# A change to a kernel

A Trainium2 kernel in raw Bass. Each change is traced through the code before it is run; then its result is given, and at the end why.

## The inputs

From the reference program:

~~~python
kernel_name = 'mk_adaln_ffn_d1_seqx_r8_5b58a1'
~~~

The reference program's inputs, by name, type and shape:

~~~text
x: float32 [32, 128, 128]
fside_BxS_0: float32 [32, 128]
itok_BxSxS_0_4: int32 [32, 128, 128]
fside_BxSxS_0: float32 [32, 128, 128]
cond_2048: float32 [32, 256]
mask_BxS_ff1: float32 [32, 128]
mask_BxS_ff0: float32 [32, 128]
L0_cond_init_mem: float32 [1, 128]
L0_cond_w_qin: float32 [128, 128]
L0_cond_b_qin: float32 [128]
L0_cond_w_pl: float32 [128, 128]
L0_cond_b_pl: float32 [128]
L0_cond_w_pc: float32 [128, 128]
L0_cond_b_pc: float32 [128]
L0_cond_w_q: float32 [128, 384]
L0_cond_b_q: float32 [128]
L0_cond_w_k: float32 [128, 384]
L0_cond_b_k: float32 [128]
L0_cond_w_v: float32 [128, 384]
L0_cond_b_v: float32 [128]
L0_cond_w_pk: float32 [128, 128]
L0_cond_b_pk: float32 [128]
L0_cond_w_pv: float32 [128, 128]
L0_cond_b_pv: float32 [128]
L0_cond_w_mu: float32 [128, 256]
L0_cond_b_mu: float32 [128]
L0_cond_w_cb: float32 [128, 256]
L0_cond_b_cb: float32 [128]
L0_ffn_gate_w: float32 [8, 128]
L0_ffn_w1: float32 [8, 128, 512]
L0_ffn_b1: float32 [8, 512]
L0_ffn_w2: float32 [8, 512, 128]
L0_ffn_b2: float32 [8, 128]
~~~

## The kernel

This version passes the check below. Parts that the changes do not touch are left out, as marked.

~~~python
import concourse.bass as bass
from concourse import mybir
from contextlib import ExitStack
B, N, D = 32, 128, 128
TOK = B * N
STEPS = 4
TYPES = 4
E, F = 8, 512
FC = F // 128
UG = 2
UNITS = 4
GROUPS = B // (UG * UNITS)
UT = UG * N
SG = 4
NT = TOK // 128
KTOP = 2
MT = -(-(KTOP * TOK // 128 + E - 1) // 8) * 8
ALPHA = 0.2
BIG = 9000000000000000.0
AC = 2 * TYPES
VW = D + AC
WNAMES = (["qinT"] + [f"qtT{t}" for t in range(STEPS)] + ["pkT", "pvT"] + ["k0", "k1", "k2", "q0", "q1", "q2"]
          + ["plT", "pcT", "v0T", "v1T", "v2T", "mu0T", "mu1T", "cb0T", "cb1T", "mu0", "mu1"])
SMALL = [("gateT", E), ("w1T", TYPES), ("w2T", TYPES), ("b_qt", STEPS)] + [
    (b, 1) for b in ("b_qin", "b_pl", "b_pc", "b_q", "b_k", "b_pk", "b_pv", "b_mu", "b_cb", "init")]
WOFF = {}
WCOLS = 0
# ... lines 28 to 30 left out
COMMAND_COLS = WOFF["k0"]
def build(nc, xT, x, mask, adj, fsT, wpack, bvrow, w1, b1, w2, b2, ident_d, bf_d, rcf_d, rcb_d, out):
    fp32, bf16, i32 = mybir.dt.float32, mybir.dt.bfloat16, mybir.dt.int32
    ALU = mybir.AluOpType
    ACT = mybir.ActivationFunctionType
    AX = mybir.AxisListType
    TB = STEPS * B
    ctx = ExitStack()
    with ctx:
        def sb(name, shape, dt=fp32):
            return ctx.enter_context(nc.sbuf_tensor(name, shape, dt))
        def sem(name):
            return ctx.enter_context(nc.semaphore(name))
        W = sb("W", [128, WCOLS])
        def w(name, width=D):
            return W[:, WOFF[name]:WOFF[name] + width]
# ... lines 47 to 50 left out
        BFC = 256 + UG * TYPES * 128 * 2
# ... lines 52 to 56 left out
        Q = sb("Q", [128, 3, TYPES])
# ... lines 58 to 69 left out
        KW = sb("KW", [128, TB, TYPES])
# ... lines 71 to 119 left out
        OC = 8
        lob = sb("lob", [128, NT * KTOP], bf16)
        hib = sb("hib", [128, NT * KTOP], bf16)
        ohl = [sb(f"ohl{j}", [128, OC, 128], bf16) for j in range(2)]
        ohh = [sb(f"ohh{j}", [128, OC, MT], bf16) for j in range(2)]
        ohr = [sb(f"ohr{j}", [128, OC, 2, MT], bf16) for j in range(2)]
        zero = sb("zero", [128, 2 * MT], bf16)
        slot = sb("slot", [128, MT])
        none = sb("none", [128, MT])
        rows = sb("rows", [128, MT // 4 + 2, 2, 4], i32)
        rows_c = [sb(f"rows_c{h}", [128, 2, 4], i32) for h in range(2)]
        rcf = sb("rcf", [128, 128 + 1 + E * E])
        rf_iota = rcf[:, 0:128]
        rf_place = rcf[:, 128:129]
        rf_tri = rcf[:, 129:].rearrange("p (a b) -> p a b", a=E)
        RB = 128 + 2 * NT * E + 2 * E + 1
        rcb = sb("rcb", [128, RB + 128 + NT * KTOP], bf16)
        rb_iota = rcb[:, RB:RB + 128]
        rb_num = rcb[:, RB + 128:]
        rc_tri = rcb[:, 0:128]
        rc_m = rcb[:, 128:128 + 2 * NT * E].rearrange("p (h c) -> p h c", h=2)
        rc_t = rcb[:, 128 + 2 * NT * E:128 + 2 * NT * E + 2 * E].rearrange("p (h c) -> p h c", h=2)
        rc_one = rcb[:, RB - 1:RB]
        xrow = [sb(f"xrow{i}", [128, UG, D]) for i in range(2)]
        w1s = sb("w1s", [128, E, F])
        w2s = sb("w2s", [128, E, FC, D])
        b1s = sb("b1s", [128, E * FC])
        b2s = sb("b2s", [128, E, D])
        xg = [sb(f"xg{j}", [128, D]) for j in range(4)]
        xt = [sb(f"xt{j}", [128, 128]) for j in range(2)]
        w1t = [sb(f"w1t{j}", [128, F]) for j in range(2)]
        hT = [sb(f"hT{j}", [128, F]) for j in range(2)]
        yb = [sb(f"yb{j}", [128, D]) for j in range(4)]
        KF = Kef[:, :, :, :].rearrange("p c b i -> p (c b i)")
        XW = SG * D
        xres = [(W[:, q * XW:(q + 1) * XW] if q < 5 else KF[:, (q - 5) * XW:(q - 4) * XW]).rearrange("p (b d) -> p b d", b=SG)
                for q in range(NT // SG)]
        YW = SG * KTOP * D
        w1f = w1s[:, :, :].rearrange("p e f -> p (e f)")
        w2f = w2s[:, :, :, :].rearrange("p e c d -> p (e c d)")
        yin = [(w1f[:, q * YW:(q + 1) * YW] if q < 4 else w2f[:, (q - 4) * YW:(q - 3) * YW]).rearrange(
            "p (b k d) -> p b k d", b=SG, k=KTOP) for q in range(NT // SG)]
        xm_s = nc.dram_tensor("xm_rows", [128, NT, D], fp32, kind="Internal").ap()
        xm_d = xm_s.rearrange("p t d -> (p t) d")
        y_s = nc.dram_tensor("expert_rows", [128, NT, KTOP, D], fp32, kind="Internal").ap()
        y_d = y_s.rearrange("p t k d -> (p t k) d")
        PS = [ctx.enter_context(nc.psum_tensor(f"ps{i}", [128, 512], fp32)) for i in range(8)]
        ps_pc, ps_v, ps_s, ps_pt, ps_msg, ps_mu, ps_x = PS[0], PS[1], PS[2:4], PS[4], PS[5], PS[6], PS[7]
        ps_act = ps_msg[:, :].bitcast(bf16)[:, 0:128]
        CC = TYPES * (1 + STEPS)
# ... lines 170 to 217 left out
        T = STEPS
        s_xs = [sem(f"rows_stored_{j}") for j in range(2)]
        s_gwork = sem("gate_steps")
        s_sel = sem("choices_ready")
        s_rp = sem("routing_product")
        s_cnt = sem("tile_counts_ready")
        s_te = sem("tile_experts_ready")
        s_oh = sem("one_hots_ready")
        s_ohp = sem("one_hots_read")
        s_ohh = sem("tile_one_hots_ready")
        s_ohg = sem("tile_one_hots_by_column_ready")
        s_oha = sem("tile_one_hots_by_place_ready")
        s_row = sem("index_row_copied")
        s_turn = sem("pool_turns")
        s_g = [sem(f"gathered_{j}") for j in range(4)]
        s_sc = [sem(f"scattered_{j}") for j in range(4)]
        s_xtp = sem("x_transposed")
        s_xt = sem("x_rows_ready")
        s_up = sem("up_product")
        s_w1t = sem("first_weights_ready")
        s_hr = sem("hidden_rows_ready")
        s_dn = sem("down_product")
        s_y = sem("result_ready")
        s_xr = sem("residual_loaded")
        s_yr = [sem(f"results_loaded_{q}") for q in range(NT // SG)]
        s_o1 = sem("first_choice_added")
        s_o2 = sem("second_choice_scaled")
        s_o = sem("output_ready")
        s_out = sem("stored")
        def rep(a, n, many):
            return a.unsqueeze(1).to_broadcast([128, many, n])
        def cols(a, c, n, many):
            return a[:, bass.ds(c, many)].unsqueeze(2).to_broadcast([128, many, n])
        def at(i):
            return slice(i, i + 1) if isinstance(i, int) else bass.ds(i, 1)
        def need(eng, semaphore, count):
            if not (isinstance(count, int) and count <= 0):
                eng.wait_ge(semaphore, count)
        def stages(eng, quarter):
            def group(p, first):
                for u in units:
                    quarter(u, p, 0, p * T * UNITS + u, True, u < 3 and not first, not first)
                with eng.Fori(1, T - 1) as t:
                    for u in units:
                        quarter(u, p, t, (p * T + t) * UNITS + u, False, False, False)
                for u in units:
                    quarter(u, p, T - 1, (p * T + T - 1) * UNITS + u, False, u == 3, False)
            group(0, True)
            with eng.Fori(1, GROUPS) as p:
                group(p, False)
            for u in units:
                quarter(u, GROUPS, 0, GROUPS * T * UNITS + u, False, u < 3, True)
        def entering(i):
            return not (isinstance(i, int) and i >= GROUPS * T * UNITS)
        def running(i, lag):
            return not isinstance(i, int) or 0 <= i - lag < GROUPS * T * UNITS
        def behind(u, p, t, lag):
            v = (u - lag) % UNITS
            if u >= lag:
                return v, p, t
            return (v, p - 1, T - 1) if isinstance(t, int) and t == 0 else (v, p, t - 1)
        def i_round(i, j):
            return (i - j % 4) // 4 + 1 if isinstance(i, int) else rounds[0] * 2 + 1 + j // 4
        rounds = [None]
        def tiles(eng, step, experts=False):
            def body(r, i, last):
                word = [Experts(eng, r)] if experts else []
                for j in range(8):
                    step(i + j, j, 8 - j if last else 16, *word)
            with eng.Fori(0, MT // 8 - 1) as k:
                rounds[0] = k
                body(k, k * 8, False)
            body(MT // 8 - 1, MT - 8, True)
        class Experts:
            def __init__(self, eng, r):
                self.eng, self.r, self.words = eng, r, []
            def read(self):
                self.words.append(self.eng.value_load(te[0:1, at(self.r + len(self.words))], min_val=0, max_val=E ** 8 - 1))
            def __call__(self, n):
                return (self.words[n // 8] >> (3 * (n % 8))) & (E - 1)
        block = ctx.enter_context(nc.Block())
        from_one = [s_xs, s_xt, s_hr, s_y]
        @block.sync
        def _(sp):
            for group in from_one:
                for one in group if isinstance(group, list) else [group]:
                    sp.sem_inc(one, 1)
            sp.sem_inc(s_dn, 2)
            sp.sem_inc(s_ohp, 2)
            for dst, src in ((W[:, 0:COMMAND_COLS], wpack[:, 0:COMMAND_COLS]), (fs[:, :], fsT)):
                sp.dma_start(dst, src).then_inc(s_w, 16)
            def load_x(u, tok):
                sp.dma_start(xs[u][:, :], xT[:, bass.ds(tok, UT)]).then_inc(s_x[u], 16)
            def load_edges(u, g):
                sp.dma_start(ad[u][:, :, :], adj[bass.ds(g, UG), :, :].rearrange("g i j -> i g j")).then_inc(s_x[u], 16)
            def load_mask(u, tok):
                sp.dma_start(mk[u][:, :], mask[bass.ds(tok, UT)].partition_broadcast(128)).then_inc(s_x[u], 16)
            sp.dma_start(W[:, COMMAND_COLS:], wpack[:, COMMAND_COLS:]).then_inc(s_w2, 16)
            for u in units:
                load_x(u, u * UT)
                load_mask(u, u * UT)
                if u == 0:
                    for dst, src in ((bv[:, :], bvrow.partition_broadcast(128)), (bfc[:, :], bf_d), (idr[:, :], ident_d)):
                        sp.dma_start(dst, src).then_inc(s_const, 16)
                load_edges(u, u * UG)
            with sp.Fori(1, GROUPS) as p:
                tok = [sp.snap((p * UNITS + u) * UT) for u in units]
                g = [sp.snap((p * UNITS + u) * UG) for u in units]
                used = [sp.snap(p * UNITS + u - 3) for u in units]
                masked = [sp.snap((p * T - 2) * UNITS + u + 1) for u in units]
                for u in units:
                    sp.wait_ge(s_cxp, used[u])
                    load_x(u, tok[u])
                    sp.wait_ge(s_eq, used[u])
                    load_edges(u, g[u])
                for u in units:
                    sp.wait_ge(s_mur, masked[u])
                    load_mask(u, tok[u])
            x_t = x.rearrange("(q g) n d -> q n g d", g=SG)
            out_t = out.rearrange("(q g) n d -> q n g d", g=SG)
            sp.wait_ge(s_grr, GROUPS * UNITS)
            sp.wait_ge(s_mur, GROUPS * T * UNITS)
            sp.wait_ge(s_pn, GROUPS * T * UNITS)
            for q in range(NT // SG):
                sp.dma_start(xres[q], x_t[q]).then_inc(s_xr, 16)
            for j in range(4):
                sp.wait_ge(s_sc[j], 16 * (MT // 4 + 1))
            for q in range(NT // SG):
                sp.dma_start(yin[q], y_s[:, q * SG:(q + 1) * SG, :, :]).then_inc(s_yr[q], 16)
            for q in range(NT // SG):
                sp.wait_ge(s_o, q + 1)
                sp.dma_start(out_t[q], xres[q]).then_inc(s_out, 16)
            sp.wait_ge(s_out, 16 * (NT // SG))
        @block.tensor
        def _(pe):
            def mm(o, l, r, start=True, stop=True, **k):
                return nc.tensor.matmul(o, l, r, start=start, stop=stop, **k)
            pe.wait_ge(s_w, 32)
            mm(PS[0][:, 0:B], w("qinT"), fs[:, :]).then_inc(s_pp, 1)
            pe.wait_ge(s_pv_, 1)
            for t in range(T):
                last = mm(PS[1][:, t * B:(t + 1) * B], w(f"qtT{t}"), qbase[:, :])
# ... lines 360 to 381 left out
            def local(u, p, i):
                k = p * UNITS + u
                pe.wait_ge(s_x[u], 48 * (p + 1))
                need(pe, s_vac, i)
                for b in range(UG):
                    o = ps_v[:, b * 256:b * 256 + D + CC]
                    xb = xs[u][:, b * N:(b + 1) * N]
                    mm(o[:, 0:D + TYPES], xb, v0q[:, :], stop=False, skip_group_check=True)
                    last = mm(o[:, D + TYPES:], xb, Kef[:, 0, bass.ds(k * UG + b, 1), :].rearrange("p b c -> p (b c)"),
                              start=False, skip_group_check=True)
                last.then_inc(s_lp, 1)
            def local_gate(u, p):
                k = p * UNITS + u
                need(pe, s_grr, k - 3)
                need(pe, s_cx, k)
                mm(ps_x[:, 0:UT], w("plT"), xs[u][:, :]).then_inc(s_plp, 1)
            def local_combined(u, p):
                pe.wait_ge(s_pl, p * UNITS + u + 1)
                mm(ps_x[:, 0:UT], w("cb0T"), xs[u][:, :]).then_inc(s_cxp, 1)
            def context(u, i):
                pe.wait_ge(s_mur, i - 3)
                need(pe, s_prod, i)
                mm(ps_pc[:, 0:UT], w("pcT"), xc[u][:, :]).then_inc(s_pc, 1)
            def values(u, p, i, new):
                pe.wait_ge(s_prod, i + 1)
                pe.wait_ge(s_wx, 3 * (i + 1))
                need(pe, s_vac, i)
                if new:
                    pe.wait_ge(s_xc0, p * UNITS + u + 1)
                    pe.wait_ge(s_lr, p * UNITS + u + 1)
                for b in range(UG):
                    o = ps_v[:, b * VW:(b + 1) * VW]
                    mm(o, xc[u][:, b * N:(b + 1) * N], wx[u][:, b, 0, :], stop=False)
                    last = mm(o, prod[u][:, b * N:(b + 1) * N], wx[u][:, b, 1, :], start=False)
                last.then_inc(s_vp, 1)
            def score_rows(u, i):
                pe.wait_ge(s_spl, i + 1)
                need(pe, s_mg, i - 2)
                need(pe, s_at, i)
                nc.tensor.transpose(ps_act, parts[u][:, :, :].rearrange("p b c -> p (b c)"), identb).then_inc(s_ap, 1)
            def edge_scores(v, pb, i, b):
                if b == 0:
                    pe.wait_ge(s_at, i + 1)
                    pe.wait_ge(s_eq, pb * UNITS + v + 1)
                need(pe, s_sm, UG * i + b - 1)
                o = ps_s[b]
                mm(o[:, :], acT[v][:, :], selA[:, b, :], stop=False)
                for r in range(TYPES):
                    mm(o[:, r * N:(r + 1) * N], selC[:, b, r, :], acT[v][:, :], start=False, stop=False)
                mm(o[:, :], negid, eqn[v][:, b, :, :].rearrange("p r j -> p (r j)"), start=False).then_inc(s_s, 1)
            def probs_T(v, i):
                need(pe, s_pt, i)
                pe.wait_ge(s_pn, i + 1)
                for b in range(UG):
                    last = nc.tensor.transpose(ps_pt[:, b * N:(b + 1) * N], pn[v][:, b, :], ident)
                last.then_inc(s_ptp, 1)
            def message(v, i):
                pe.wait_ge(s_pt, i + 1)
                need(pe, s_mg, i)
                pe.wait_ge(s_at, min(i + 3, GROUPS * T * UNITS) if isinstance(i, int) else i + 3)
                for b in range(UG):
                    last = mm(ps_msg[:, b * N:(b + 1) * N], vac[v][:, b, 0:D], pT[v][:, b, :])
                last.then_inc(s_mp, 1)
            def update_context(v, i, last):
                need(pe, s_mur, i)
                mm(ps_mu[:, 0:UT], cmT[:, 0, :] if last else w("mu0T"), xc[v][:, :], stop=False)
            def update_message(v, i, last):
                pe.wait_ge(s_mg, i + 1)
                mm(ps_mu[:, 0:UT], cmT[:, 1, :] if last else w("mu1T"), msg[v][:, :, :].rearrange("p b i -> p (b i)"),
                   start=False).then_inc(s_mu, 1)
            def gate_and_rows(v, f, i):
                pe.wait_ge(s_mur, i + 1)
                pe.wait_ge(s_cx, min(f + UNITS, GROUPS * UNITS) if isinstance(f, int) else f + UNITS)
                for b in range(UG):
                    mm(ps_x[:, b * E:(b + 1) * E], xm[v][:, b * N:(b + 1) * N], w("gateT", E))
                for b in range(UG):
                    last = nc.tensor.transpose(ps_x[:, (b + 1) * 128:(b + 2) * 128], xm[v][:, b * N:(b + 1) * N], ident)
                last.then_inc(s_gr, 1)
# ... lines 460 to 474 left out
                    context(u, i)
                if running(i, 3):
                    message(vd, i - 3)
                if running(i, 1):
                    edge_scores(vb, pb, i - 1, 0)
                if new:
                    local_combined(u, p)
                if entering(i):
                    values(u, p, i, new)
                if running(i, 3):
                    update_message(vd, i - 3, last)
                if running(i, 1):
                    edge_scores(vb, pb, i - 1, 1)
            stages(pe, quarter)
            pe.wait_ge(s_fw, 32)
            pe.wait_ge(s_sc[1], 16)
            pe.wait_ge(s_sel, 1)
            flat = selb[:, :, :].rearrange("p t e -> p (t e)")
            for h in range(2):
                last = mm(PS[0][:, h:h + 1], flat[:, h * 128:(h + 1) * 128], rc_one)
            last.then_inc(s_rp, 1)
            pe.wait_ge(s_cnt, 1)
            mm(PS[1][:, 0:NT * E], rc_tri, flat, stop=False)
            for h in range(2):
                mm(PS[1][:, 0:NT * E], cntb[:, h:h + 1].to_broadcast([128, 128]), rc_m[:, h, :], start=False, stop=h == 1)
            for h in range(2):
                last = mm(PS[2][:, 0:E], cntb[:, h:h + 1].to_broadcast([128, 128]), rc_t[:, h, :], start=h == 0, stop=h == 1)
            last.then_inc(s_rp, 1)
            slots = PS[3][:, 0:2 * MT]
            mm(slots, zero[:, 0:128], zero[:, :], stop=False, skip_group_check=True)
            with pe.Fori(0, NT * KTOP // (2 * OC)) as k:
                for h in range(2):
                    pe.wait_ge(s_oh, k * 2 + h + 1)
                    pe.wait_ge(s_oha, k * 2 + h + 1)
                    pe.wait_ge(s_ohg, k * 2 + h + 1)
                    for c in range(OC):
                        last = mm(slots, ohl[h][:, c, :], ohr[h][:, c, :, :].rearrange("p a m -> p (a m)"),
                                  start=False, stop=False, skip_group_check=True)
                    last.then_inc(s_ohp, 1)
            mm(slots, zero[:, 0:128], zero[:, :], start=False, skip_group_check=True).then_inc(s_rp, 1)
            def x_transpose(i, j):
                pe.wait_ge(s_g[j % 4], i_round(i, j) * 16)
                pe.wait_ge(s_xt, i + 1)
                nc.tensor.transpose(PS[6][:, 0:128], xg[j % 4][:, :], ident).then_inc(s_xtp, 1)
            def up(i, j):
                pe.wait_ge(s_xt, i + 2)
                need(pe, s_hr, i)
                pe.wait_ge(s_w1t, i + 1)
                for c in range(FC):
                    last = mm(PS[j % 2][:, c * 128:(c + 1) * 128], w1t[j % 2][:, c * 128:(c + 1) * 128], xt[j % 2][:, :])
                last.then_inc(s_up, 1)
            def down(i, j, e):
                pe.wait_ge(s_hr, i + 2)
                pe.wait_ge(s_y, i + 1)
                for c in range(FC):
                    last = mm(PS[4 + j % 2][:, 0:D], hT[j % 2][:, c * 128:(c + 1) * 128],
                              w2s[:, bass.ds(e, 1), c, :].rearrange("p e f -> p (e f)"), start=c == 0, stop=c == FC - 1)
                last.then_inc(s_dn, 1)
# ... lines 533 to 539 left out
            def step(i, j, left, expert):
                if left > 2:
                    up(i + 2, j + 2)
                if left > 3:
                    x_transpose(i + 3, j + 3)
                if j == 0:
                    expert.read()
                down(i, j, expert(j))
            tiles(pe, step, experts=True)
        @block.scalar
        def _(act):
            def actv(o, i, f, **k):
                return nc.scalar.activation(o, i, f, **k)
            act.wait_ge(s_warm, 1)
            actv(warm[:, :], warm[:, :], ACT.Exp)
            act.wait_ge(s_q, 2)
            actv(qb_e[:, :], qb_e[:, :], ACT.Exp).then_inc(s_pe_, 1)
            act.wait_ge(s_pp, 2)
            for t in range(T):
                last = actv(cmd[:, t * B:(t + 1) * B], PS[1][:, t * B:(t + 1) * B], ACT.Identity, bias=W[:, WOFF["b_qt"] + t:WOFF["b_qt"] + t + 1])
            last.then_inc(s_pe_, 1)
            act.wait_ge(s_x[UNITS - 1], 48)
            for dst, src in ((w1s[:, :, :], w1), (w2s[:, :, :, :], w2)):
                act.dma_start(dst, src).then_inc(s_fw, 16)
            act.wait_ge(s_pp, 9)
            actv(Kef[:, 2, :, :].rearrange("p b (t i) -> p b t i", t=T),
                 PS[5][:, :].rearrange("p (t b i) -> p b t i", t=T, b=B), ACT.Copy).then_inc(s_kc, 1)
            def quarter(u, p, t, i, new, last, old):
# ... lines 568 to 570 left out
                if running(i, 3):
                    act.wait_ge(s_ptp, i - 2)
                    actv(pT[vd][:, :, :], ps_pt[:, 0:UT].rearrange("p (b i) -> p b i", b=UG), ACT.Copy).then_inc(s_pt, 1)
                if old:
                    f = (p - 1) * UNITS + u
                    act.wait_ge(s_gr, f + 1)
                    actv(lg[:, bass.ds(f * UG, UG), :], ps_x[:, 0:UG * E].rearrange("p (b e) -> p b e", b=UG), ACT.Copy)
                    act.wait_ge(s_xs[u % 2], 16 * ((p - 1) * 2 + u // 2) + 1)
                    actv(xrow[u % 2][:, :, :], ps_x[:, 128:128 + UT].rearrange("p (b d) -> p b d", b=UG), ACT.Copy).then_inc(s_grr, 1)
                if running(i, 1):
                    act.wait_ge(s_ap, i)
                    actv(acT[vb][:, :], ps_act, ACT.Copy).then_inc(s_at, 1)
                if new:
                    act.wait_ge(s_plp, p * UNITS + u + 1)
                    actv(pl[u][:, :], ps_x[:, 0:UT], ACT.Identity, bias=w("b_pl", 1)).then_inc(s_pl, 1)
                if running(i, 3):
                    act.wait_ge(s_mp, i - 2)
                    for b in range(UG):
                        one = actv(msg[vd][:, b, :], ps_msg[:, b * N:(b + 1) * N], ACT.Copy,
                                   scale=cv[:, at(td * B + (pd * UNITS + vd) * UG + b)])
                    one.then_inc(s_mg, 1)
                if running(i, 2):
                    act.wait_ge(s_lk, i - 1)
                    for b in range(UG):
                        actv(pr[vc][:, b, :], pr[vc][:, b, :], ACT.Exp, bias=nm[vc][:, b:b + 1],
                             accum_out=rs[vc][:, b:b + 1]).then_inc(s_ex, 1)
                if new:
                    act.wait_ge(s_cxp, p * UNITS + u + 1)
                    actv(cbx[u][:, :], ps_x[:, 0:UT], ACT.Identity, bias=b_cm[:, :]).then_inc(s_cx, 1)
                if old:
                    act.wait_ge(s_grr, f + 1)
                    act.dma_start(xm_s[:, bass.ds(f * UG, UG), :], xrow[u % 2][:, :, :]).then_inc(s_xs[u % 2], 16)
            stages(act, quarter)
            act.wait_ge(s_gx, 1)
            actv(g1[:, :, :], g1[:, :, :], ACT.Exp).then_inc(s_exg, 1)
            with act.Fori(0, NT * KTOP // (2 * OC)) as k:
                for h in range(2):
                    act.wait_ge(s_ohh, k * 2 + h + 1)
                    actv(ohr[h][:, :, 0, :], ohh[h][:, :, :], ACT.Copy, scale=rf_place).then_inc(s_oha, 1)
            def x_out(i, j):
                act.wait_ge(s_xtp, i + 1)
                actv(xt[j % 2][:, :], PS[6][:, 0:128], ACT.Copy).then_inc(s_xt, 1)
            def hidden(i, j, e):
                act.wait_ge(s_up, i + 1)
                act.wait_ge(s_dn, i + 1)
                for c in range(FC):
                    last = actv(hT[j % 2][:, c * 128:(c + 1) * 128], PS[j % 2][:, c * 128:(c + 1) * 128], ACT.Relu,
                                bias=b1s[:, bass.ds(e * FC + c, 1)])
                last.then_inc(s_hr, 1)
            act.wait_ge(s_te, 1)
            act.wait_ge(s_sc[2], 16)
            first = Experts(act, 0)
            first.read()
            x_out(0, 0)
            x_out(1, 1)
            hidden(0, 0, first(0))
            x_out(2, 2)
            hidden(1, 1, first(1))
            def step(i, j, left, expert):
                if left > 3:
                    x_out(i + 3, j + 3)
                if j == 0 or j == 5 and left > 8:
                    expert.read()
                if left > 2:
                    hidden(i + 2, j + 2, expert(j + 2))
            tiles(act, step, experts=True)
            for q in range(NT // SG):
                act.wait_ge(s_yr[q], 16)
                for b in range(SG):
                    t = q * SG + b
                    last = actv(yin[q][:, b, 1, :], yin[q][:, b, 1, :], ACT.Copy, scale=gk[:, t:t + 1, 1])
                last.then_inc(s_o2, 1)
        @block.gpsimd
        def _(pool):
            g = nc.gpsimd
            pool.wait_ge(s_x[UNITS - 1], 48)
            for j, (dst, src) in enumerate(((rcf[:, :], rcf_d), (rcb[:, :], rcb_d),
                                            (b1s[:, :], b1), (b2s[:, :, :], b2.partition_broadcast(128)))):
                g.dma_start(dst, src).then_inc(s_sc[j], 16)
            pool.wait_ge(s_pv_, 4)
            pool.wait_ge(s_kc, 1)
            def step_weights(u, p, t, i, new):
                need(pool, s_vp, i - 3)
                need(pool, s_vac, i - 3)
                if new:
                    pool.wait_ge(s_lr, p * UNITS + u + 1)
                pool.sem_inc(s_turn, 1)
                g.tensor_copy(loc[u][:, :, D + TYPES:].unsqueeze(2), locC[u][:, :, at(t), :]).then_inc(s_wx, 1)
                for c in range(2):
                    g.tensor_copy(wx[u][:, :, c, D + TYPES:],
                                  Kef[:, c + 1, bass.ds((p * UNITS + u) * UG, UG), bass.ds(t * TYPES, TYPES)]).then_inc(s_wx, 1)
            def quarter(u, p, t, i, new, last, old):
                vc, _, _ = behind(u, p, t, 2)
                if entering(i):
                    step_weights(u, p, t, i, new)
                if running(i, 2):
                    pool.wait_ge(s_ri, i - 1)
                    g.tensor_tensor(pn[vc][:, :, :], pr[vc][:, :, :], ri[vc][:, :].unsqueeze(2).to_broadcast([128, UG, N]),
                                    ALU.mult).then_inc(s_pn, 1)
            stages(pool, quarter)
            with pool.Fori(0, NT * KTOP // (2 * OC)) as k:
                for h in range(2):
                    q = k * 2 + h
                    pool.wait_ge(s_ohh, q + 1)
                    g.tensor_tensor(ohr[h][:, :, 1, :], ohh[h][:, :, :], cols(rb_num, q * OC, MT, OC), ALU.mult).then_inc(s_ohg, 1)
            def next_rows(r):
                pool.wait_ge(s_row, r + 1)
                pool.sem_inc(s_turn, 1)
            def gather(h, j):
                g.indirect_dma_start(xg[j][:, :], None, xm_d,
                                     bass.IndirectOffsetOnAxis(ap=rows_c[h][:, 1, j:j + 1], axis=0)).then_inc(s_g[j], 16)
            def scatter(i, h, j):
                pool.wait_ge(s_y, i + 2)
                pool.sem_inc(s_turn, 1)
                g.indirect_dma_start(y_d, bass.IndirectOffsetOnAxis(ap=rows_c[h][:, 0, j:j + 1], axis=0), yb[j][:, :], None,
                                     bounds_check=KTOP * TOK - 1, oob_is_err=False).then_inc(s_sc[j], 16)
            for j in range(2):
                pool.wait_ge(s_xs[j], 8 * GROUPS * UNITS + 1)
            next_rows(0)
            for j in range(4):
                gather(0, j)
            next_rows(1)
            for j in range(4):
                pool.wait_ge(s_xtp, j + 1)
                pool.sem_inc(s_turn, 1)
                gather(1, j)
            def round4(r, h, more):
                next_rows(r)
                for j in range(4):
                    if more:
                        pool.wait_ge(s_xtp, (r - 1) * 4 + j + 1)
                        pool.sem_inc(s_turn, 1)
                        gather(h, j)
                    scatter((r - 2) * 4 + j, h, j)
            with pool.Fori(1, MT // 8) as k:
                round4(k * 2, 0, True)
                round4(k * 2 + 1, 1, True)
            round4(MT // 4, 0, False)
            round4(MT // 4 + 1, 1, False)
        @block.vector
        def _(dve):
# ... lines 712 to 716 left out
            dve.wait_ge(s_pp, 1)
            v.tensor_scalar(qb_r[:, :], PS[0][:, 0:B], w("b_qin", 1), 0.0, ALU.add, ALU.max).then_inc(s_q, 1)
            v.tensor_scalar(qb_e[:, :], PS[0][:, 0:B], w("b_qin", 1), 0.0, ALU.add, ALU.min).then_inc(s_q, 1)
            dve.wait_ge(s_pe_, 1)
            dve.wait_ge(s_q, 2)
            v.scalar_tensor_tensor(qbase[:, :], qb_e[:, :], -1.0, qb_r[:, :], ALU.add, ALU.add).then_inc(s_pv_, 1)
            dve.wait_ge(s_w2, 16)
            for u in units:
# ... lines 725 to 728 left out
            dve.wait_ge(s_pp, 3)
            v.tensor_scalar(ck[:, :], PS[2][:, 0:TB], w("b_pk", 1), None, ALU.add).then_inc(s_cvr, 1)
            dve.wait_ge(s_cvr, 1)
            for i in range(TYPES):
                last = v.tensor_scalar(KW[:, :, i], ck[:, :], W[:, WOFF["w2T"] + i:WOFF["w2T"] + i + 1], None, ALU.mult)
            last.then_inc(s_pv_, 1)
            v.tensor_scalar(cv[:, :], PS[2][:, TB:2 * TB], w("b_pv", 1), None, ALU.add).then_inc(s_cvr, 1)
            dve.wait_ge(s_pp, 4)
            v.tensor_copy(Q[:, :, :], PS[6][:, 0:3 * TYPES].rearrange("p (c i) -> p c i", c=3)).then_inc(s_cvr, 1)
# ... lines 738 to 743 left out
            def key_vectors(c):
                return v.tensor_copy(Kef[:, c, :, :].rearrange("p b (t i) -> p b t i", t=T),
                                     PS[3 + c][:, :].rearrange("p (t b i) -> p b t i", t=T, b=B))
# ... lines 747 to 759 left out
            def start_unit(u, p, i):
                dve.wait_ge(s_x[u], 48 * (p + 1))
                need(dve, s_mu, i - 3)
                v.tensor_scalar(xc[u][:, :], mk[u][:, :], w("init", 1), None, ALU.mult).then_inc(s_xc0, 1)
            def edge_mask(u, i, r):
                if r == 0:
                    need(dve, s_s, UG * (i - 3))
                one = v.tensor_scalar(eqn[u][:, :, r, :], ad[u][:, :, :], r + 1, None, ALU.not_equal)
                if r == TYPES - 1:
                    one.then_inc(s_eq, 1)
            def local(u, p, i):
                k = p * UNITS + u
                dve.wait_ge(s_lp, k + 1)
                need(dve, s_wx, 3 * (i - 3))
                o = ps_v[:, :].rearrange("p (g c) -> p g c", g=UG)
                v.tensor_tensor(loc[u][:, :, 0:D], o[:, :, 0:D], bv[:, :].unsqueeze(1).to_broadcast([128, UG, D]), ALU.add)
                v.tensor_tensor(loc[u][:, :, D:D + TYPES], o[:, :, D:D + TYPES],
                                bcst[:, 0:TYPES].unsqueeze(1).to_broadcast([128, UG, TYPES]), ALU.add)
                v.tensor_tensor(locC[u][:, :, :, :].rearrange("p b t i -> p b (t i)"), o[:, :, D + TYPES:D + CC],
                                bcst[:, TYPES:].rearrange("p (b c) -> p b c", b=B)[:, bass.ds(k * UG, UG), :], ALU.add).then_inc(s_lr, 1)
            def edge_max(v_, i, b):
                dve.wait_ge(s_s, UG * i + b + 1)
                v.tensor_reduce(sc[v_][:, b, :], ps_s[b][:, :].rearrange("p (r j) -> p j r", r=TYPES),
                                AX.X, ALU.max).then_inc(s_sm, 1)
            def quarter(u, p, t, i, new, last, old):
# ... lines 785 to 793 left out
                if new:
                    v.tensor_scalar(prod[u][:, :], mk[u][:, :], pc0[:, :], w("b_pc", 1), ALU.mult, ALU.add).then_inc(s_pr0, 1)
                    dve.wait_ge(s_pr0, p * UNITS + u + 1)
                    dve.wait_ge(s_pl, p * UNITS + u + 1)
                    v.tensor_tensor(prod[u][:, :], prod[u][:, :], pl[u][:, :], ALU.mult).then_inc(s_prod, 1)
                elif entering(i):
                    dve.wait_ge(s_pc, (p * (T - 1) + t - 1) * UNITS + u + 1)
                    v.scalar_tensor_tensor(prod[u][:, :], ps_pc[:, 0:UT], w("b_pc", 1), pl[u][:, :], ALU.add, ALU.mult).then_inc(s_prod, 1)
                if running(i, 2):
                    dve.wait_ge(s_le, i - 1)
# ... lines 804 to 809 left out
                if entering(i):
                    dve.wait_ge(s_vp, i + 1)
                    v.tensor_tensor(vac[u][:, :, :], ps_v[:, 0:UG * VW].rearrange("p (g c) -> p g c", g=UG),
                                    loc[u][:, :, :], ALU.add).then_inc(s_vac, 1)
                    score = vac[u][:, :, D:]
                    if new:
# ... lines 816 to 818 left out
                if last:
                    dve.wait_ge(s_mu, i - 2)
                    dve.wait_ge(s_cx, pd * UNITS + vd + 1)
                    v.tensor_tensor(xm[vd][:, :], ps_mu[:, 0:UT], cbx[vd][:, :], ALU.add).then_inc(s_mur, 1)
                elif running(i, 3):
                    dve.wait_ge(s_mu, i - 2)
                    v.scalar_tensor_tensor(xc[vd][:, :], ps_mu[:, 0:UT], w("b_mu", 1), mk[vd][:, :], ALU.add, ALU.mult).then_inc(s_mur, 1)
                if entering(i):
                    if new:
# ... lines 828 to 834 left out
                    if new:
                        edge_mask(u, i, 3)
                    dve.wait_ge(s_st, 3 * i + 3)
                    v.tensor_tensor(parts[u][:, 0:UG, 2 * AC:3 * AC], rest[u][:, :, :], parts[u][:, 0:UG, AC:2 * AC], ALU.subtract).then_inc(s_spl, 1)
                if running(i, 1):
                    edge_max(vb, i - 1, 1)
            stages(dve, quarter)
            def bc(a):
                return a[:, :].unsqueeze(2).to_broadcast([128, NT, E])
            rk = rank[:, :].unsqueeze(1).to_broadcast([128, NT, E])
            steps = [0]
            def link(ins):
                ins.then_inc(s_gwork, 1)
                steps[0] += 1
                dve.wait_ge(s_gwork, steps[0])
            for j in range(4):
                dve.wait_ge(s_sc[j], 16)
            dve.wait_ge(s_grr, GROUPS * UNITS)
            link(v.tensor_reduce(gm[:, :], lg[:, :, :], AX.X, ALU.max))
            v.tensor_tensor(g1[:, :, :], lg[:, :, :], bc(gm), ALU.subtract).then_inc(s_gx, 1)
            dve.wait_ge(s_exg, 1)
            link(v.tensor_reduce(gm[:, :], g1[:, :, :], AX.X, ALU.add))
            link(v.reciprocal(gm[:, :], gm[:, :]))
            link(v.tensor_tensor(g1[:, :, :], g1[:, :, :], bc(gm), ALU.mult))
            def pick(prob, sel, k):
                link(v.tensor_reduce(gk[:, :, k], prob[:, :, :], AX.X, ALU.max))
                link(v.tensor_tensor(g3[:, :, :], prob[:, :, :], gk[:, :, k:k + 1].to_broadcast([128, NT, E]), ALU.is_equal))
                link(v.tensor_tensor(g3[:, :, :], g3[:, :, :], rk, ALU.mult))
                link(v.tensor_reduce(gm[:, :], g3[:, :, :], AX.X, ALU.max))
                link(v.tensor_tensor(sel[:, :, :], g3[:, :, :], bc(gm), ALU.is_equal))
            pick(g1, sel1, 0)
            link(v.scalar_tensor_tensor(g2[:, :, :], sel1[:, :, :], -2.0, g1[:, :, :], ALU.mult, ALU.add))
            pick(g2, sel2, 1)
            v.tensor_tensor(selb[:, :, :], sel1[:, :, :], sel2[:, :, :], ALU.add).then_inc(s_sel, 1)
            dve.wait_ge(s_rp, 1)
            v.memset(zero[:, :], 0.0)
            v.tensor_copy(cntb[:, :], PS[0][:, 0:2]).then_inc(s_cnt, 1)
            dve.wait_ge(s_rp, 2)
            link(v.tensor_scalar(ti[:, :], PS[2][:, 0:E], 127.0, None, ALU.add))
            link(v.tensor_scalar(ti[:, :], ti[:, :], 7, None, ALU.arith_shift_right))
            link(v.tensor_copy(tf[:, :], ti[:, :]))
            link(v.tensor_tensor(t88[:, :, :], rf_tri[:, :, :], tf[:, :].unsqueeze(1).to_broadcast([128, E, E]), ALU.mult))
            link(v.tensor_reduce(tb[:, :], t88[:, :, :], AX.X, ALU.add))
            link(v.scalar_tensor_tensor(g2[:, :, :], tb[:, :].unsqueeze(1).to_broadcast([128, NT, E]), 128.0,
                                        PS[1][:, 0:NT * E].rearrange("p (t e) -> p t e", e=E), ALU.mult, ALU.add))
            for k, sel in enumerate((sel1, sel2)):
                link(v.tensor_tensor(g3[:, :, :], sel[:, :, :], g2[:, :, :], ALU.mult))
                link(v.tensor_reduce(pos[:, :, k], g3[:, :, :], AX.X, ALU.add))
# ... lines 883 to 887 left out
            with dve.Fori(0, NT * KTOP // (2 * OC)) as k:
                for h in range(2):
                    q = k * 2 + h
                    dve.wait_ge(s_ohp, q + 1)
                    v.tensor_tensor(ohh[h][:, :, :], cols(hib, q * OC, MT, OC), rep(rb_iota[:, 0:MT], MT, OC), ALU.is_equal).then_inc(s_ohh, 1)
                    v.tensor_tensor(ohl[h][:, :, :], cols(lob, q * OC, 128, OC), rep(rb_iota, 128, OC), ALU.is_equal).then_inc(s_oh, 1)
            dve.wait_ge(s_rp, 3)
# ... lines 895 to 898 left out
            def by4(a):
                return a.rearrange("p (r j) -> p r j", j=4)
            v.memset(rows[:, 0:2, 0, :], 0)
            v.memset(rows[:, MT // 4:, 1, :], 0)
            v.tensor_tensor(rows[:, 2:, 0, :], by4(slot[:, :]), by4(none[:, :]), ALU.add)
            link(v.tensor_copy(rows[:, 0:MT // 4, 1, :], by4(slot[:, :])))
            link(v.tensor_scalar(rows[:, 0:MT // 4, 1, :], rows[:, 0:MT // 4, 1, :], 1, None, ALU.arith_shift_right))
            def copy_row(r, h):
                v.tensor_copy(rows_c[h][:, :, :], rows[:, at(r), :, :].rearrange("p r a j -> p (r a) j")).then_inc(s_row, 1)
            copy_row(0, 0)
            copy_row(1, 1)
            link(v.tensor_tensor(tge[:, :, :], rf_iota[0:1, 0:MT].unsqueeze(2).to_broadcast([1, MT, E - 1]),
                                 tb[0:1, 1:E].unsqueeze(1).to_broadcast([1, MT, E - 1]), ALU.is_ge))
            link(v.tensor_reduce(tef[:, :], tge[:, :, :], AX.X, ALU.add))
            link(v.tensor_copy(tep[:, :], tef[:, 7::8]))
            for n in range(6, -1, -1):
                link(v.scalar_tensor_tensor(tep[:, :], tep[:, :], float(E), tef[:, n::8], ALU.mult, ALU.add))
            v.tensor_copy(te[:, :], tep[:, :]).then_inc(s_te, 1)
            def first_weights(i, j, e):
                need(dve, s_up, i - 1)
                v.tensor_copy(w1t[j % 2][:, :], w1s[:, bass.ds(e, 1), :].rearrange("p e f -> p (e f)")).then_inc(s_w1t, 1)
            dve.wait_ge(s_te, 1)
            dve.wait_ge(s_fw, 32)
            first = Experts(dve, 0)
            first.read()
            for j in range(3):
                first_weights(j, j, first(j))
            def step(i, j, left, expert):
                if j == 0 or j == 5 and left > 8:
                    expert.read()
                if left > 3:
                    first_weights(i + 3, j + 3, expert(j + 3))
                if j % 4 == 0:
                    dve.wait_ge(s_xtp, min(i + 4, MT) if isinstance(i, int) else i + 4)
                    copy_row(i // 4 + 2 if isinstance(i, int) else rounds[0] * 2 + 2 + j // 4, j // 4)
                e = expert(j)
                dve.wait_ge(s_dn, i + 3)
                dve.wait_ge(s_sc[j % 4], i_round(i, j) * 16)
                v.tensor_tensor(yb[j % 4][:, :], PS[4 + j % 2][:, 0:D], b2s[:, bass.ds(e, 1), :].rearrange("p e f -> p (e f)"), ALU.add).then_inc(s_y, 1)
            tiles(dve, step, experts=True)
            dve.wait_ge(s_xr, 16 * (NT // SG))
            for q in range(NT // SG):
                dve.wait_ge(s_yr[q], 16)
                for b in range(SG):
                    t = q * SG + b
                    v.scalar_tensor_tensor(xres[q][:, b, :], yin[q][:, b, 0, :], gk[:, t:t + 1, 0], xres[q][:, b, :],
                                           ALU.mult, ALU.add).then_inc(s_o1, 1)
                dve.wait_ge(s_o1, (q + 1) * SG)
                dve.wait_ge(s_o2, q + 1)
                v.tensor_tensor(xres[q], xres[q], yin[q][:, :, 1, :], ALU.add).then_inc(s_o, 1)
def kernel(**inputs):
    import numpy as np
    import ml_dtypes
    import concourse.bacc as bacc
# ... lines 953 to 977 left out
    rcf = np.concatenate([np.tile(place, (128, 1)), place[:, None],
                          np.tile(np.tril(np.ones((E, E)), -1).reshape(1, -1), (128, 1))], 1).astype(np.float32)
# ... lines 980 to 982 left out
    rcb = np.concatenate([place[:, None] < place[None, :]] + [earlier[h * 128:(h + 1) * 128] for h in range(2)]
                         + [same[h * 128:(h + 1) * 128, :E] for h in range(2)] + [np.ones((128, 1)), np.tile(place, (128, 1)), np.tile(np.arange(NT * KTOP) + 1, (128, 1))], 1).astype(ml_dtypes.bfloat16)
    arrays = {
# ... lines 986 to 989 left out
        "ident_d": np.concatenate([eye, np.tile(np.arange(E, 0, -1, dtype=np.float32), (128, 1))], 1), "bf_d": consts,
# ... lines 991 to 994 left out
    for name, arr in list(arrays.items()):
        arrays[name] = arr = np.ascontiguousarray(arr)
        args[name] = nc.dram_tensor(name, arr.shape, mybir.dt.from_np(arr.dtype), kind="ExternalInput").ap()
    args["out"] = nc.dram_tensor("out", (B, N, D), mybir.dt.float32, kind="ExternalOutput").ap()
# ... lines 999 to 1001 left out
~~~

## The check

Each version is built for the chip and then run in the instruction-level simulator with its race detector on. The run must end, and the outputs must be finite and agree with the reference within bounds. A version can fail by a data race, a semaphore race, a deadlock, NaN or inf, wrong values, a read of memory that it has not written, or a refusal by the build. The simulator fills memory that was never written with NaN and refuses most reads of bytes that still belong to an earlier tile. The race detector takes semaphore waits and drains, with what follows from them, as order. Queue order serves between TensorE's matmuls and transposes, except in the row-tile case below; on another engine it does not order a compute instruction's write after an earlier compute instruction's read, whatever the distance. It also counts as data races, when nothing orders them, two engines on one PSUM bank and 32-partition quadrant, reads included; two matmuls from different row tiles of one tiling mode into one bank and quadrant; and two Pool instructions in which different Q7 cores both read or both write the same 16 partitions, the cores being counted from each operand's start partition. A wait on an engine's compute instruction covers its earlier compute instructions. Most reads of SBUF or PSUM bytes last written under another tensor's name are refused, padding included.

## Change 1, to the kernel above

~~~diff
--- before.py
+++ after.py
@@ -149,7 +149,7 @@
         xt = [sb(f"xt{j}", [128, 128]) for j in range(2)]
         w1t = [sb(f"w1t{j}", [128, F]) for j in range(2)]
         hT = [sb(f"hT{j}", [128, F]) for j in range(2)]
-        yb = [sb(f"yb{j}", [128, D]) for j in range(4)]
+        yb = [sb(f"yb{j}", [128, D]) for j in range(8)]
         KF = Kef[:, :, :, :].rearrange("p c b i -> p (c b i)")
         XW = SG * D
         xres = [(W[:, q * XW:(q + 1) * XW] if q < 5 else KF[:, (q - 5) * XW:(q - 4) * XW]).rearrange("p (b d) -> p b d", b=SG)
@@ -230,7 +230,7 @@
         s_row = sem("index_row_copied")
         s_turn = sem("pool_turns")
         s_g = [sem(f"gathered_{j}") for j in range(4)]
-        s_sc = [sem(f"scattered_{j}") for j in range(4)]
+        s_sc = [sem(f"scattered_{j}") for j in range(8)]
         s_xtp = sem("x_transposed")
         s_xt = sem("x_rows_ready")
         s_up = sem("up_product")
@@ -296,13 +296,14 @@
             def __call__(self, n):
                 return (self.words[n // 8] >> (3 * (n % 8))) & (E - 1)
         block = ctx.enter_context(nc.Block())
-        from_one = [s_xs, s_xt, s_hr, s_y]
+        from_one = [s_xs, s_xt, s_hr]
         @block.sync
         def _(sp):
             for group in from_one:
                 for one in group if isinstance(group, list) else [group]:
                     sp.sem_inc(one, 1)
             sp.sem_inc(s_dn, 2)
+            sp.sem_inc(s_y, 2)
             sp.sem_inc(s_ohp, 2)
             for dst, src in ((W[:, 0:COMMAND_COLS], wpack[:, 0:COMMAND_COLS]), (fs[:, :], fsT)):
                 sp.dma_start(dst, src).then_inc(s_w, 16)
@@ -340,8 +341,8 @@
             sp.wait_ge(s_pn, GROUPS * T * UNITS)
             for q in range(NT // SG):
                 sp.dma_start(xres[q], x_t[q]).then_inc(s_xr, 16)
-            for j in range(4):
-                sp.wait_ge(s_sc[j], 16 * (MT // 4 + 1))
+            for j in range(8):
+                sp.wait_ge(s_sc[j], 16 * (MT // 8 + 1))
             for q in range(NT // SG):
                 sp.dma_start(yin[q], y_s[:, q * SG:(q + 1) * SG, :, :]).then_inc(s_yr[q], 16)
             for q in range(NT // SG):
@@ -487,7 +488,7 @@
                     edge_scores(vb, pb, i - 1, 1)
             stages(pe, quarter)
             pe.wait_ge(s_fw, 32)
-            pe.wait_ge(s_sc[1], 16)
+            pe.wait_ge(s_sc[2], 16)
             pe.wait_ge(s_sel, 1)
             flat = selb[:, :, :].rearrange("p t e -> p (t e)")
             for h in range(2):
@@ -618,7 +619,8 @@
                                 bias=b1s[:, bass.ds(e * FC + c, 1)])
                 last.then_inc(s_hr, 1)
             act.wait_ge(s_te, 1)
-            act.wait_ge(s_sc[2], 16)
+            act.wait_ge(s_sc[4], 16)
+            act.wait_ge(s_sc[5], 16)
             first = Experts(act, 0)
             first.read()
             x_out(0, 0)
@@ -644,8 +646,12 @@
         def _(pool):
             g = nc.gpsimd
             pool.wait_ge(s_x[UNITS - 1], 48)
-            for j, (dst, src) in enumerate(((rcf[:, :], rcf_d), (rcb[:, :], rcb_d),
-                                            (b1s[:, :], b1), (b2s[:, :, :], b2.partition_broadcast(128)))):
+            h = E // 2
+            for j, (dst, src) in enumerate((
+                    (rcf[:, 0:128], rcf_d[:, 0:128]), (rcf[:, 128:], rcf_d[:, 128:]),
+                    (rcb[:, 0:RB], rcb_d[:, 0:RB]), (rcb[:, RB:], rcb_d[:, RB:]),
+                    (b1s[:, 0:h * FC], b1[:, 0:h * FC]), (b1s[:, h * FC:], b1[:, h * FC:]),
+                    (b2s[:, 0:h, :], b2[0:h, :].partition_broadcast(128)), (b2s[:, h:, :], b2[h:, :].partition_broadcast(128)))):
                 g.dma_start(dst, src).then_inc(s_sc[j], 16)
             pool.wait_ge(s_pv_, 4)
             pool.wait_ge(s_kc, 1)
@@ -680,10 +686,10 @@
                 g.indirect_dma_start(xg[j][:, :], None, xm_d,
                                      bass.IndirectOffsetOnAxis(ap=rows_c[h][:, 1, j:j + 1], axis=0)).then_inc(s_g[j], 16)
             def scatter(i, h, j):
-                pool.wait_ge(s_y, i + 2)
+                pool.wait_ge(s_y, i + 3)
                 pool.sem_inc(s_turn, 1)
-                g.indirect_dma_start(y_d, bass.IndirectOffsetOnAxis(ap=rows_c[h][:, 0, j:j + 1], axis=0), yb[j][:, :], None,
-                                     bounds_check=KTOP * TOK - 1, oob_is_err=False).then_inc(s_sc[j], 16)
+                g.indirect_dma_start(y_d, bass.IndirectOffsetOnAxis(ap=rows_c[h][:, 0, j:j + 1], axis=0), yb[h * 4 + j][:, :], None,
+                                     bounds_check=KTOP * TOK - 1, oob_is_err=False).then_inc(s_sc[h * 4 + j], 16)
             for j in range(2):
                 pool.wait_ge(s_xs[j], 8 * GROUPS * UNITS + 1)
             next_rows(0)
@@ -847,7 +853,7 @@
                 ins.then_inc(s_gwork, 1)
                 steps[0] += 1
                 dve.wait_ge(s_gwork, steps[0])
-            for j in range(4):
+            for j in range(8):
                 dve.wait_ge(s_sc[j], 16)
             dve.wait_ge(s_grr, GROUPS * UNITS)
             link(v.tensor_reduce(gm[:, :], lg[:, :, :], AX.X, ALU.max))
@@ -933,8 +939,8 @@
                     copy_row(i // 4 + 2 if isinstance(i, int) else rounds[0] * 2 + 2 + j // 4, j // 4)
                 e = expert(j)
                 dve.wait_ge(s_dn, i + 3)
-                dve.wait_ge(s_sc[j % 4], i_round(i, j) * 16)
-                v.tensor_tensor(yb[j % 4][:, :], PS[4 + j % 2][:, 0:D], b2s[:, bass.ds(e, 1), :].rearrange("p e f -> p (e f)"), ALU.add).then_inc(s_y, 1)
+                dve.wait_ge(s_sc[j], 16 * (i // 8 + 1 if isinstance(i, int) else rounds[0] + 1))
+                v.tensor_tensor(yb[j][:, :], PS[4 + j % 2][:, 0:D], b2s[:, bass.ds(e, 1), :].rearrange("p e f -> p (e f)"), ALU.add).then_inc(s_y, 1)
             tiles(dve, step, experts=True)
             dve.wait_ge(s_xr, 16 * (NT // SG))
             for q in range(NT // SG):
~~~

### Trace

1. The diff, hunk by hunk.
- `yb`: 4 buffers become 8, each [128, 128] fp32.
- `s_sc`: 4 semaphores become 8.
- `s_y` leaves `from_one`; `sp.sem_inc(s_y, 2)` replaces its start of 1.
- SP final wait: eight semaphores to `16 * (MT // 8 + 1)`.
- PE constant wait: `s_sc[1]` becomes `s_sc[2]`.
- ACT bias wait: `s_sc[2]` becomes `s_sc[4]` and `s_sc[5]`.
- Pool: four constant loads become eight half loads, one per `s_sc[j]`.
- `scatter`: waits `s_y` at `i + 3`, reads `yb[h * 4 + j]`, increments `s_sc[h * 4 + j]`.
- DVE routing: waits all eight constant semaphores.
- DVE result: waits `s_sc[j]` at a count per 8 tiles, writes `yb[j]`.

2. Sizes. TOK = 4096, so `KTOP * TOK // 128` = 64 and MT = 72. `tiles` makes 8 loop trips for tiles 0 to 63, then a static body for 64 to 71. The `yb` growth is 4 × 512 = 2048 bytes per partition; the total cannot be formed, because allocations are left out.

3. Do the split loads cover everything, and do the readers wait for the right half? `rcf` splits at 128 of 193 columns. `rcb` splits at RB = 128 + 512 + 16 + 1 = 657. `rc_tri`, `rc_m`, `rc_t` and `rc_one` all lie below column 657, so PE's wait on `s_sc[2]` covers them. `rf_place` sits at column 128 (load 1) and `rb_num` in load 3. Their ACT and Pool readers wait on `s_ohh`, which DVE raises after `for j in range(8): dve.wait_ge(s_sc[j], 16)`. `b1s` splits at 16 of 32 columns, loads 4 and 5, both waited for by ACT. `b2s` halves, loads 6 and 7, are covered by the DVE loop. The split at byte 1314 is a multiple of the bf16 size, which the Trainium skill (SBUF, operand start alignment) asks for. The local `h = E // 2` is shadowed by the parameters of `gather`, `scatter` and `round4`. These closures hold.

4. Can the new start of `s_y` let PE overwrite a result? `down(i)` waits `s_y >= i + 1`; less the 2 from SP, that is results 0 to i-2. `down(i)` writes PS[4 + i % 2], last read by result i-2. At i = 2, `s_y >= 3` means result 0 is read. At i = 71, 72 - 2 = 70 results, through 69. The overlap with result i-1 falls in the other bank. `scatter(i)` at `i + 3` means i + 1 results, so its own is written. Could DVE increments satisfy PE's first wait in place of SP's? Result 0 needs `down(0)`, which needs `s_y >= 1`, which only SP can supply. No semaphore race there.

5. Scatter slots. `scatter((r - 2) * 4 + j, h, j)` with h = r % 2 gives slot i % 8: round 2 handles tiles 0 to 3 in slots 0 to 3, and round 3 tiles 4 to 7 in slots 4 to 7. Result i waits for constant load plus i // 8 scatters. Result 7 needs `s_sc[7] >= 16`, result 8 needs `s_sc[0] >= 32`, so scatter 0 has finished reading `yb[0]`. Result 71 needs `s_sc[7] >= 144`, meaning scatter 63. SP waits for 160 = 1 load + 9 scatters. Scatter i + 8 follows result i + 8, which waited for scatter i, so two DMAs never share one count in flight. The `yb` reuse is sound.

6. Did the old, tighter `s_sc` wait order anything besides `yb`? Scatter also reads its indices: `ap=rows_c[h][:, 0, j:j + 1]`. There are still only two `rows_c`, and DVE rewrites them with `copy_row(i // 4 + 2 ..., j // 4)`, copying both the scatter row and the gather row. For the rewrite at step i, with r = i / 4 + 2, the former content served round r - 2: gathers i to i + 3 and scatters i - 8 to i - 5.

7. Old order at step 8, `copy_row(4, 0)`: result 7 earlier in DVE's stream waited `s_sc[3] >= 32`, so scatter 3 was complete, and results 4 to 6 likewise covered scatters 0 to 2. The index reads were closed by that.

8. New order at step 8. DVE has run results 0 to 7, with waits `s_sc[0..7] >= 16`, all met by constant loads. No scatter is covered. The only wait left before the copy is `dve.wait_ge(s_xtp, ...)` at 12, meaning tile 11's transpose, hence gather 11. Does gather 11 cover scatter 3? Round 2 on Pool issues gather 8, scatter 0, gather 9, scatter 1, gather 10, scatter 2, gather 11, scatter 3. Scatter 3 comes after gather 11, so nothing that follows from gather 11 includes it.

9. Is there another path from scatter 3 to this copy? `s_turn` is only incremented in the printed lines. Gather 12 would follow scatter 3, but DVE at step 8 needs transposes only to 11. `first_weights(11)` waits `s_up >= 10`, which is up to tile 9. The result wait on `s_dn` so far was 10, down of tile 7. None reaches a gather past 11. The partly omitted PE start (533 to 539) precedes its tile loop and cannot observe scatter 3 unless it waits on Pool; the printed waits give no such path.

10. So DVE's write of `rows_c[0][:, 0, 3]` and scatter 3's index read are unordered. A middle trip repeats it: step 36 rewrites `rows_c[1]`, last used by scatter 31, while result 35 waited only for scatter 27. The last copies recur in the static body: step 64 waits `s_xtp >= 68` and writes row 18 over indices of scatter 59, with results covered only through scatter 55. For scatters i - 8 to i - 6, Pool at least issued them before gather i + 3, yet the Trainium skill (DMA) says DMAs on one engine or queue are not ordered by issue alone, so these are weaker too.

11. Weighing. Loads, counts, PSUM banks and the final waits hold. The index rows kept a depth of two rounds while the results moved to eight slots, and the `s_sc` wait that protected the rows moved four tiles back. On some schedules scatter 3 could also use row 4's indices, which would misplace rows, but the missing order exists whatever the timing. The forecast is a data race on `rows_c` between the Pool scatter's index read and DVE's `copy_row`.

Verdict before the run: it fails with a data race (chance of passing: 8 in 100).

### Result

The version failed with a data race.

~~~text
RaceCondition: Single-core race (core 0)
WRITE(rows_c0) without proper synchronization with prior op READ(rows_c0) that updates scattered_3 to 32, but this WRITE only waited on scattered_3 >= 16.
Prior Instruction I-4563 :  PL DMACopy out=[dt.float32@expert_rows_set:[[128, 8192], [1, 128]]] in=[dt.float32@yb3_set:[[128, 128], [1, 128]], dt.int32@rows_c0_set+3:[[8, 128], [1, 1]], R[Pool_val_8191_4561]] queue=qPoolDynamic mode=Copy oob_is_err=False cce_op=AluOpType.bypass single_packet=False ant_dge_precooked=False  update:S[scattered_3]+=16
Current Instruction I-6074 : DVE TensorCopy out=[dt.int32@rows_c0_set:[[8, 128], [1, 8]]] in=[dt.int32@rows_set:R[DVE_tmp_6083][[160, 128], [1, 8]]]  update:S[index_row_copied]++1
~~~

## Trying a fix

Steps 8 and 10 found it: the message's READ is scatter 3, raising scattered_3 to 32; the WRITE is `copy_row` at step 8, which waited for 16. A repair can wait for all four scatters' counts before either rewrite; moving DVE's waits there serves both `rows_c` and keeps eight slots.

~~~diff
--- before.py
+++ after.py
@@ -937,8 +937,9 @@
                 if j % 4 == 0:
                     dve.wait_ge(s_xtp, min(i + 4, MT) if isinstance(i, int) else i + 4)
+                    for n in range(j, j + 4):
+                        dve.wait_ge(s_sc[n], 16 * (i // 8 + 1 if isinstance(i, int) else rounds[0] + 1))
                     copy_row(i // 4 + 2 if isinstance(i, int) else rounds[0] * 2 + 2 + j // 4, j // 4)
                 e = expert(j)
                 dve.wait_ge(s_dn, i + 3)
-                dve.wait_ge(s_sc[j], 16 * (i // 8 + 1 if isinstance(i, int) else rounds[0] + 1))
                 v.tensor_tensor(yb[j][:, :], PS[4 + j % 2][:, 0:D], b2s[:, bass.ds(e, 1), :].rearrange("p e f -> p (e f)"), ALU.add).then_inc(s_y, 1)
             tiles(dve, step, experts=True)
~~~

At step i the moved waits cover scatters i - 8 to i - 5, exactly the old row's readers, and still precede the four results that reuse those slots. Step 8 asks 32, step 64 asks 144. Scatter 3 needs row 2 from step 0, result 3 and gather 11, all without step 8, so no cycle appears. No space is added. The main risk is another fault hidden behind this one. Chance of passing: 88 in 100.

The patched version passed the check.

The pass confirms that the wait loop before `copy_row` closes the reported race with no deadlock; the patched version was not run on a chip. It cures the fault and keeps eight slots. Results i to i + 2 give up starting before scatter i - 5 lands. "exactly the old row's readers" is false: gathers i to i + 3 read that row too, and the `s_xtp` wait covers them. The `j == 4` rewrite is mended as well.

## Why change 1 failed

The deciding rule stands in the check: the detector takes semaphore waits and drains, with what follows from them, as order, so an engine's rewrite of bytes that a DMA reads must be ordered after that read, by such a wait or drain or by what follows from them. Before the change, the result waits placed ahead of `copy_row` supplied it as a side effect. The Trainium skill (Architecture, The Big Picture) calls unsynced concurrent access a real hazard: on a chip, scatter 3 could take row 4's indices and store a row in the wrong place (not run).

The trace in hindsight. The forecast of a data race was right. Step 8's claim of one wait left before the copy overlooks `s_up >= 10` in `first_weights(11)`, which step 9 then counts. Steps 6 to 8 decided it, and their deciding points hold: the index row's reuse, the wait that moved back, and gather 11 issued ahead of scatter 3. Step 9 rested partly on the omitted PE start. The message confirms the missing order for one scatter; whether the detector also objects to scatters 0 to 2, step 10's weaker case, stays open, though the patched version waits for them too. Step 10 words the DMA rule too widely: within one queue of one DMA engine a later packet's write does come after an earlier packet's read, but issue order alone orders nothing across engines, over which a DMA's packets may be spread.

To carry over. When a change deepens one ring of buffers and loosens the semaphore wait that guarded it, list what else that wait ordered, such as the rewrite of the index row that the same DMA reads, and check that each such access is still ordered after the DMA's use, by a wait of its own or by what follows from other waits.
